# A change to a kernel

A Trainium2 kernel in Tile for eight cores. Each change is traced through the code before it is run; then its result is given, and at the end why.

## The inputs

From the reference program:

~~~python
kernel_name = 'mk_flamingo_gated_d1_seqx_r8_bae4a1'
~~~

The reference program's inputs, by name, type and shape, before any split over the cores:

~~~text
x: bfloat16 [8, 128, 256]
ctx_2048: bfloat16 [8, 128, 256]
g_xattn: bfloat16 [1]
g_ffn: bfloat16 [1]
L0_xattn_ssm_kernel: bfloat16 [16, 256]
L0_xattn_D: bfloat16 [16]
L0_ffn_w_gate: bfloat16 [1024, 256]
L0_ffn_w_up: bfloat16 [1024, 256]
L0_ffn_w_down: bfloat16 [256, 1024]
~~~

## The kernel

This version passes the check below.

~~~python
import concourse.bass as bass
from concourse import mybir
from concourse.libnrt import PhysicalAddress, get_dma_mask_from_physical
from concourse.masks import make_identity
from concourse.replica_groups import logical_to_physical_core_id
BF = mybir.dt.bfloat16
F16 = mybir.dt.float16
F32 = mybir.dt.float32
U16 = mybir.dt.uint16
ALU = mybir.AluOpType
ACT = mybir.ActivationFunctionType
AX = mybir.AxisListType
WOFF = 130.0
AOFF = 1536.0
EPS = 1e-5
def input_shard_spec():
    ax = ("core_a", "core_b", "hbm")
    return {
        "x": (None, ax, None),
        "ctx_2048": (None, ax, None),
        "L0_xattn_ssm_kernel": (ax, None),
        "L0_xattn_D": (ax,),
    }
def kernel(tc, ins, outs):
    with tc.sbuf_pool(name="sb", bufs=1) as sb, \
            tc.psum_pool(name="psA", bufs=4) as psA, \
            tc.psum_pool(name="psT", bufs=2) as psT, \
            tc.psum_pool(name="psB", bufs=1) as psB:
        with tc.manual_schedule():
            y, every, col, cc = body(tc, ins, sb, psA, psT, psB)
        finish(tc, outs[0], y, every, col, cc)
def body(tc, ins, sb, psA, psT, psB):
    nc = tc.nc
    V, S, G, T = nc.vector, nc.scalar, nc.gpsimd, nc.tensor
    def st(shape, dt, name):
        return sb.tile(shape, dt, name=name)
    kp = st([1, 2, 384], BF, "kp")
    xr = st([128, 256], BF, "xr")
    kr = st([128, 256], BF, "kr")
    gg = st([128, 4], BF, "gg")
    M = st([128, 2, 256], BF, "M")
    wT = [st([128, 2, 1024], BF, "wgT"), st([128, 2, 1024], BF, "wuT"), st([128, 8, 256], BF, "wdT")]
    wnames = ["L0_ffn_w_gate", "L0_ffn_w_up", "L0_ffn_w_down"]
    ident = st([128, 128], BF, "ident")
    G.dma_start(out=kr[:], in_=ins["ctx_2048"][:, :, :].rearrange("b m l -> m b l"))
    make_identity(nc, ident[:])
    G.dma_start(out=gg[:, 2:4], in_=ins["L0_xattn_D"][:].partition_broadcast(128))
    def load_w(k, hf):
        nc.sync.dma_start_transpose(out=wT[k][:, :, hf * 512:(hf + 1) * 512],
                                    in_=ins[wnames[k]][hf * 512:(hf + 1) * 512, :])
    V.memset(kp[:, :, 0:128], 0.0)
    nc.sync.dma_start(out=xr[:], in_=ins["x"][:, :, :].rearrange("b m l -> m b l"))
    nc.sync.dma_start(out=kp[0:1, :, 128:384], in_=ins["L0_xattn_ssm_kernel"][:, :].unsqueeze(0))
    nc.sync.dma_start(out=gg[:, 0:1], in_=ins["g_xattn"][:].partition_broadcast(128))
    load_w(0, 0)
    kap = kp[:, :, :]
    for h in range(2):
        nc.sync.dma_start(out=M[:, h, :], in_=bass.AP(
            kap.tensor, kap.offset + 128 + 384 * h, [list(kap.ap[0]), [-1, 128], [1, 256]]))
    load_w(0, 1)
    load_w(1, 0)
    load_w(1, 1)
    for hf in range(2):
        nc.sync.dma_start_transpose(out=wT[2][:, :, hf * 128:(hf + 1) * 128],
                                    in_=ins[wnames[2]][hf * 128:(hf + 1) * 128, :])
    identh = st([128, 128], F16, "identh")
    ones = st([128, 128], F32, "ones")
    cst = st([128, 5], F32, "cst")
    onec = st([128, 1], BF, "onec")
    negc = st([128, 1], BF, "negc")
    tg = st([128, 2], F32, "tg")
    wu_ = st([128, 1], F32, "wu_")
    dsc = st([128, 2], F32, "dsc")
    C = st([128, 2, 257], BF, "C")
    Dd = st([128, 2, 128], BF, "Dd")
    wsrc = st([128, 512], BF, "wsrc")
    V.memset(cst[:, 0:1], -0.5)
    V.memset(cst[:, 1:2], -WOFF)
    V.memset(cst[:, 2:3], -AOFF)
    V.memset(cst[:, 3:4], AOFF)
    V.memset(cst[:, 4:5], WOFF)
    S.activation(wu_[:], cst[:, 0:1], ACT.Sigmoid)
    V.memset(wsrc[:], 0.0)
    V.memset(negc[:], -WOFF)
    V.memset(onec[:], 1.0)
    V.memset(ones[:], 1.0 / 262144.0)
    V.memset(C[:], -1.0 / 256.0)
    V.memset(C[:, :, 256:257], 1.0 / 256.0)
    misc = psB.tile([128, 16], F32, name="misc")
    def warm(n, cols=128):
        wrm = psA.tile([128, 512], F32, name="Y", tag="Y")
        for _ in range(n):
            T.matmul(wrm[:, 0:cols], lhsT=wsrc[:, 0:128], rhs=wsrc[:, 0:cols], start=True, stop=True)
    warm(6, 256)
    s6 = st([128, V.BN_STATS_DIM], F32, "s6")
    mv1 = st([128, V.BN_AGGR_DIM], F32, "mv1")
    rs1 = st([128, 1], F32, "rs1")
    rt1 = st([128, 1], F32, "rt1")
    kT = st([128, 2, 128], BF, "kT")
    xTr = st([128, 2, 128], BF, "xTr")
    qT = st([128, 2, 128], BF, "qT")
    qn = st([128, 256], BF, "qn")
    kv = st([128, 2, 2, 8, 8, 8], BF, "kv")
    for lb in range(2):
        V.tensor_tensor(out=C[:, lb, lb * 128:(lb + 1) * 128], in0=C[:, lb, lb * 128:(lb + 1) * 128], in1=ident[:], op=ALU.add)
    V.tensor_copy(identh[:], ident[:])
    V.bn_stats(s6[:], xr[:])
    xTp = psT.tile([128, 2, 128], BF, name="tp", tag="tp")
    for s in range(2):
        T.transpose(xTp[:, s, :], xr[:, s * 128:(s + 1) * 128], ident[:])
    warm(2)
    kTp = psT.tile([128, 2, 128], BF, name="tp", tag="tp")
    for s in range(2):
        T.transpose(kTp[:, s, :], kr[:, s * 128:(s + 1) * 128], ident[:])
    V.bn_aggr(mv1[:], s6[:])
    V.tensor_copy(xTr[:], xTp[:])
    S.copy(kT[:], kTp[:])
    S.activation(tg[:, 0:1], gg[:, 0:1], ACT.Tanh)
    S.copy(dsc[:], gg[:, 2:4])
    for hh in range(2):
        S.activation(Dd[:, hh, :], ident[:], ACT.Copy, scale=dsc[:, hh:hh + 1])
    G.tensor_scalar(out=rs1[:], in0=mv1[:, 1:2], scalar1=1.0, scalar2=EPS, op0=ALU.mult, op1=ALU.add)
    G.tensor_tensor(out=rs1[:], in0=rs1[:], in1=cst[:, 0:1], op=ALU.pow)
    G.tensor_tensor(out=rt1[:], in0=rs1[:], in1=tg[:, 0:1], op=ALU.mult)
    warm(4)
    def mk_kv(E, s, h):
        a = kT[:, s, h * 64:(h + 1) * 64].rearrange("p (i b) -> p i b", i=8)
        E.tensor_tensor(
            out=kv[:, s, h], in0=a.unsqueeze(2).to_broadcast([128, 8, 8, 8]),
            in1=a.unsqueeze(1).to_broadcast([128, 8, 8, 8]), op=ALU.mult)
    x1 = psB.tile([128, 257], F32, name="x1")
    mk_kv(V, 0, 0)
    for s in range(2):
        T.matmul(x1[:], lhsT=xTr[:, s, :], rhs=C[:, s, :], start=(s == 0), stop=False)
    V.tensor_scalar(out=qn[:], in0=xr[:], scalar1=mv1[:, 0:1], scalar2=rt1[:], op0=ALU.subtract, op1=ALU.mult)
    mk_kv(V, 0, 1)
    mk_kv(G, 1, 1)
    G.dma_start(out=gg[:, 1:2], in_=ins["g_ffn"][:].partition_broadcast(128))
    every = st([128, 8, 256], BF, "every")
    P = st([128, 2, 8, 2, 64], BF, "P")
    Y = {}
    qTp = psT.tile([128, 2, 128], BF, name="tp", tag="tp")
    warm(6)
    for s in range(2):
        T.transpose(qTp[:, s, :], qn[:, s * 128:(s + 1) * 128], ident[:])
    def y_mm(lb, h):
        Y[lb, h] = psA.tile([128, 8, 8, 8], F32, name="Y", tag="Y")
        T.matmul(Y[lb, h][:], lhsT=Dd[:, h, :], rhs=kv[:, lb, h], start=True, stop=False)
        if lb:
            T.matmul(Y[1, h][:], lhsT=M[:, h, 128:256], rhs=kv[:, 0, h], start=False, stop=False)
        T.matmul(Y[lb, h][:], lhsT=M[:, h, 0:128], rhs=kv[:, lb, h], start=False, stop=True)
    y_mm(0, 0)
    y_mm(0, 1)
    part = st([128, 6], F32, "part")
    junk = st([128, 2048], BF, "junk")
    junk2 = st([128, 256], BF, "junk2")
    wq = [st([128, 2, 1024], BF, "wgq"), st([128, 2, 1024], BF, "wuq"), st([128, 8, 256], BF, "wdq")]
    ws = [st([128, 1], F32, f"ws{k}") for k in range(3)]
    wi = [st([128, 1], F32, f"wi{k}") for k in range(3)]
    wv = [st([128, 2048], BF, f"wv{k}") for k in range(3)]
    wa = st([128, 1024], BF, "wa")
    wflat = [wT[k][:].rearrange("p a b -> p (a b)") for k in range(3)]
    qflat = [wq[k][:].rearrange("p a b -> p (a b)") for k in range(3)]
    def absum(k, hf):
        n = wT[k].shape[2] // 2
        a = wT[k][:, :, hf * n:(hf + 1) * n]
        o = junk[:, hf * 1024:(hf + 1) * 1024].rearrange("p (a b) -> p a b", a=a.shape[1])
        S.activation(o, a, ACT.Abs, accum_out=part[:, 2 * k + hf:2 * k + hf + 1])
    def tot_mm(k):
        T.matmul(misc[:, 2 * k:2 * k + 2], lhsT=ones[:], rhs=part[:, 2 * k:2 * k + 2], start=True, stop=True)
    def tot_scale(k):
        V.tensor_scalar(out=ws[k][:], in0=misc[:, 2 * k:2 * k + 1], scalar1=misc[:, 2 * k + 1:2 * k + 2], scalar2=EPS,
                        op0=ALU.add, op1=ALU.add)
    def tot_recip(k):
        V.reciprocal(wi[k][:], ws[k][:])
    def round_(k, E=None, lo=0, hi=2048):
        (E or V).tensor_scalar(out=wv[k][:, lo:hi], in0=wflat[k][:, lo:hi], scalar1=wi[k][:], scalar2=WOFF, op0=ALU.mult, op1=ALU.add)
    def clip_(k, E=None, c=None, n=None):
        o, i = wq[k][:], wv[k][:].rearrange("p (a b) -> p a b", a=2)
        if c is not None:
            o, i = o[:, c, :], i[:, c, :]
        else:
            o, i = o[:, :, n * 512:(n + 1) * 512], i[:, :, n * 512:(n + 1) * 512]
        (E or V).tensor_scalar(out=o, in0=i, scalar1=WOFF - 1, scalar2=WOFF + 1, op0=ALU.max, op1=ALU.min)
    def qmult(lb, h, i0=0, i1=8, src=None):
        q = qT[:, lb, h * 64:(h + 1) * 64].rearrange("p (i b) -> p i b", i=8)[:, i0:i1]
        V.tensor_tensor(out=P[:, lb, i0:i1, h, :].rearrange("p i (j b) -> p i j b", j=8),
                        in0=(src if src is not None else Y[lb, h])[:, i0:i1],
                        in1=q.unsqueeze(2).to_broadcast([128, i1 - i0, 8, 8]), op=ALU.mult)
    def x1_mm(lb, i0=0, i1=8, last=False):
        for i in range(i0, i1):
            T.matmul(x1[:], lhsT=P[:, lb, i].rearrange("p h x -> p (h x)"), rhs=C[:, lb, :],
                     start=False, stop=(last and i == i1 - 1))
    absum(0, 0)
    V.tensor_copy(qT[:], qTp[:])
    mk_kv(V, 1, 0)
    y_mm(1, 0)
    y_mm(1, 1)
    qmult(0, 0)
    absum(0, 1)
    tot_mm(0)
    qmult(0, 1)
    x1_mm(0)
    qmult(1, 0, 0, 5)
    absum(1, 0)
    tot_scale(0)
    qmult(1, 1, 0, 5)
    tot_recip(0)
    round_(0, G, 0, 1024)
    x1_mm(1, 0, 5)
    qmult(1, 0, 5, 8)
    qmult(1, 1, 5, 8)
    round_(0, V, 1024, 2048)
    clip_(0, c=1)
    x1_mm(1, 5, 8, last=True)
    absum(1, 1)
    rs2 = st([128, 1], F32, "rs2")
    ssq = st([128, 1], F32, "ssq")
    mean = st([128, 1], F32, "mean")
    x1s = st([128, 256], F32, "x1s")
    am = st([128, 1], F32, "am")
    am2 = st([128, 1], F32, "am2")
    a2 = st([128, 1], F32, "a2")
    sx = st([128, 1], F32, "sx")
    xq = st([128, 256], F16, "xq")
    xT = st([128, 2, 128], BF, "xT")
    V.tensor_reduce(out=am[:], in_=x1[:, 0:256], axis=AX.X, op=ALU.max, apply_absolute_value=True)
    V.tensor_scalar(out=am2[:], in0=am[:], scalar1=EPS ** 1.5, scalar2=1.0 / 127.0, op0=ALU.max, op1=ALU.mult)
    V.reciprocal(a2[:], am2[:])
    S.activation(junk2[:], x1[:, 0:256], ACT.Square, accum_out=ssq[:])
    absum(2, 0)
    V.tensor_scalar(out=xq[:], in0=x1[:, 0:256], scalar1=a2[:], scalar2=AOFF, op0=ALU.mult, op1=ALU.add)
    tot_mm(1)
    tot_scale(1)
    clip_(0, c=0)
    warm(16)
    xqp = psT.tile([128, 2, 128], F16, name="tp", tag="tp")
    for s in range(2):
        T.transpose(xqp[:, s, :], xq[:, s * 128:(s + 1) * 128], identh[:])
    tot_recip(1)
    V.tensor_scalar(out=xT[:], in0=xqp[:], scalar1=AOFF, scalar2=None, op0=ALU.subtract)
    warm(2)
    G.tensor_scalar(out=rs2[:], in0=ssq[:], scalar1=1.0 / 256.0, scalar2=EPS, op0=ALU.mult, op1=ALU.add)
    G.tensor_tensor(out=rs2[:], in0=rs2[:], in1=cst[:, 0:1], op=ALU.pow)
    round_(1)
    fg = st([128, 1], F32, "fg")
    fu = st([128, 1], F32, "fu")
    fi = st([128, 1], F32, "fi")
    cu = st([128, 1], F32, "cu")
    bg = st([128, 1], F32, "bg")
    G.tensor_tensor(out=sx[:], in0=am2[:], in1=rs2[:], op=ALU.mult)
    G.tensor_tensor(out=fg[:], in0=sx[:], in1=ws[0][:], op=ALU.mult)
    for c in range(2):
        T.matmul(misc[:, 8:9], lhsT=xT[:, c, :], rhs=negc[:], start=(c == 0), stop=(c == 1))
    S.activation(bg[:], misc[:, 8:9], ACT.Identity, scale=fg[:])
    S.copy(cu[:], misc[:, 8:9])
    G.tensor_tensor(out=fu[:], in0=sx[:], in1=ws[1][:], op=ALU.mult)
    h = st([128, 2, 512], F32, "h")
    sig = st([128, 2, 512], F32, "sig")
    gps, ups = [], []
    def ffn_mm(k, n, lst):
        p = psA.tile([128, 512], F32, name="Y", tag="Y")
        for c in range(2):
            T.matmul(p[:], lhsT=xT[:, c, :], rhs=wq[k][:, c, n * 512:(n + 1) * 512], start=(c == 0), stop=(c == 1))
        lst.append(p)
    ffn_mm(0, 0, gps)
    ffn_mm(0, 1, gps)
    S.activation(sig[:, 0, :], gps[0][:], ACT.Sigmoid, bias=bg[:], scale=fg[:])
    clip_(1, n=0)
    clip_(1, n=1)
    S.activation(sig[:, 1, :], gps[1][:], ACT.Sigmoid, bias=bg[:], scale=fg[:])
    ffn_mm(1, 0, ups)
    V.tensor_scalar(out=wa[:].bitcast(U16).rearrange("p (a b) -> p a b", a=8), in0=wT[2][:, :, 128:256].bitcast(U16),
                    scalar1=0x7FFF, scalar2=None, op0=ALU.bitwise_and)
    ffn_mm(1, 1, ups)
    for k in range(8):
        T.matmul(misc[:, 6:7], lhsT=wa[:, k * 128:(k + 1) * 128], rhs=onec[:], start=(k == 0), stop=(k == 7))
    S.copy(part[:, 5:6], misc[:, 6:7])
    tot_mm(2)
    S.activation(tg[:, 1:2], gg[:, 1:2], ACT.Tanh)
    S.copy(mean[:], x1[:, 256:257])
    S.activation(x1s[:], x1[:, 0:256], ACT.Identity, bias=mean[:])
    hm = st([128, 2], F32, "hm")
    hs = st([128, 1], F32, "hs")
    ah = st([128, 1], F32, "ah")
    fl = st([128, 1], F32, "fl")
    V.reciprocal(fi[:], fu[:])
    G.tensor_scalar(out=fl[:], in0=fi[:], scalar1=EPS, scalar2=1.0, op0=ALU.mult, op1=ALU.mult)
    for n in range(2):
        V.scalar_tensor_tensor(out=h[:, n, :], in0=ups[n][:], scalar=cu[:], in1=sig[:, n, :], op0=ALU.add, op1=ALU.mult)
    tot_scale(2)
    tot_recip(2)
    round_(2, G, 0, 1024)
    S.activation(wv[2][:, 1024:2048], wflat[2][:, 1024:2048], ACT.Identity, scale=wi[2][:], bias=cst[:, 4:5])
    V.tensor_reduce(out=hm[:, 0:1], in_=h[:].rearrange("p a b -> p (a b)"), axis=AX.X, op=ALU.max, apply_absolute_value=True)
    V.tensor_scalar(out=hs[:], in0=hm[:, 0:1], scalar1=fl[:], scalar2=1.0 / 127.0, op0=ALU.max, op1=ALU.mult)
    V.reciprocal(ah[:], hs[:])
    for hf in range(2):
        S.activation(qflat[2][:, hf * 1024:(hf + 1) * 1024], wv[2][:, hf * 1024:(hf + 1) * 1024], ACT.Sign, bias=cst[:, 1:2])
    col = tc.collective(replica_groups=[list(range(8))], shared_outs=[every[:]], sems=1)
    cc = col.__enter__()
    c1 = st([128, 1], F32, "c1")
    c2 = st([128, 1], F32, "c2")
    c3 = st([128, 1], F32, "c3")
    G.tensor_tensor(out=c1[:], in0=fu[:], in1=ws[2][:], op=ALU.mult)
    G.tensor_tensor(out=c2[:], in0=c1[:], in1=tg[:, 1:2], op=ALU.mult)
    G.tensor_tensor(out=c3[:], in0=c2[:], in1=hs[:], op=ALU.mult)
    hq = st([128, 8, 128], F16, "hq")
    hT = st([128, 8, 128], BF, "hT")
    dn = psB.tile([128, 257], F32, name="x1")[:, 0:256]
    V.tensor_scalar(out=hq[:, 0:4, :].rearrange("p a b -> p (a b)"), in0=h[:, 0, :], scalar1=ah[:], scalar2=AOFF,
                    op0=ALU.mult, op1=ALU.add)
    V.tensor_scalar(out=hq[:, 4:8, :].rearrange("p a b -> p (a b)"), in0=h[:, 1, :], scalar1=ah[:], scalar2=AOFF,
                    op0=ALU.mult, op1=ALU.add)
    warm(30)
    for n in range(2):
        hp = psT.tile([128, 4, 128], F16, name="tp", tag="tp")
        for k in range(4):
            T.transpose(hp[:, k, :], hq[:, n * 4 + k, :], identh[:])
        V.tensor_scalar(out=hT[:, n * 4:(n + 1) * 4, :], in0=hp[:], scalar1=AOFF, scalar2=None, op0=ALU.subtract)
    for c in range(8):
        T.matmul(dn, lhsT=hT[:, c, :], rhs=wq[2][:, c, :], start=(c == 0), stop=(c == 7))
    y = st([128, 256], BF, "y")[:]
    V.scalar_tensor_tensor(out=y, in0=dn, scalar=c3[:], in1=x1s[:], op0=ALU.mult, op1=ALU.add)
    return y, every, col, cc
def finish(tc, out, y, every, col, cc):
    nc = tc.nc
    ov = out[:, :, :].rearrange("b (r m) l -> m b r l", r=8)
    (recv,) = cc.sems
    for arm in tc.SwitchCoreId([mybir.EngineType.Pool, mybir.EngineType.SP], n=128):
        me = arm.logical % 8
        cores = [PhysicalAddress.from_phys(logical_to_physical_core_id(arm.logical - me + r, 0), node_id=0)
                 for r in range(8)]
        masks = [get_dma_mask_from_physical(p.phys, cores[0].phys) for p in cores]
        cc.remote_dma(every[:, me, :], y, remote_sem=recv, pid=cores[0].pnc, routing_id=cores[0].rid,
                      dma_engine_mask=masks[me])
        if me == 0:
            cc.wait_inc(recv, sum(bin(m).count("1") for m in masks), acquire=[every[:]])
            nc.sync.dma_start(out=ov, in_=every[:])
    col.__exit__(None, None, None)
~~~

## The check

Each version is built for the chip and then run in the instruction-level simulator with its race detector on. The run must end, and the outputs must be finite and agree with the reference within bounds. A version can fail by a data race, a semaphore race, a deadlock, NaN or inf, wrong values, a read of memory that it has not written, or a refusal by the build. The simulator fills memory that was never written with NaN and refuses most reads of bytes that still belong to an earlier tile. Tile gives a tile its slot at its first write; tiles of one tag take their slots in the order in which the code first writes them, while other ready work may be reordered; a deadlock over slots is found when the kernel is built.

## Change 1, to the kernel above

~~~diff
--- before.py
+++ after.py
@@ -34,7 +34,7 @@
     V, S, G, T = nc.vector, nc.scalar, nc.gpsimd, nc.tensor
     def st(shape, dt, name):
         return sb.tile(shape, dt, name=name)
-    kp = st([1, 2, 384], BF, "kp")
+    kp = st([1, 384], BF, "kp")
     xr = st([128, 256], BF, "xr")
     kr = st([128, 256], BF, "kr")
     gg = st([128, 4], BF, "gg")
@@ -42,27 +42,32 @@
     wT = [st([128, 2, 1024], BF, "wgT"), st([128, 2, 1024], BF, "wuT"), st([128, 8, 256], BF, "wdT")]
     wnames = ["L0_ffn_w_gate", "L0_ffn_w_up", "L0_ffn_w_down"]
     ident = st([128, 128], BF, "ident")
+    kern = ins["L0_xattn_ssm_kernel"]
+    kern0 = kern[:, :]
+    kap = kp[:, :]
+    V.memset(kp[:, 0:128], 0.0)
+    nc.sync.dma_start(out=xr[:], in_=ins["x"][:, :, :].rearrange("b m l -> m b l"))
     G.dma_start(out=kr[:], in_=ins["ctx_2048"][:, :, :].rearrange("b m l -> m b l"))
+    S.dma_start(out=kp[0:1, 128:384], in_=kern[0:1, :])
+    S.dma_start(out=gg[:, 2:4], in_=ins["L0_xattn_D"][:].partition_broadcast(128))
+    mr = st([128, 256], BF, "mr")
+    G.dma_start(out=mr[:], in_=bass.AP(kern0.tensor, kern0.offset + 129, [[1, 128], [1, 256]]))
     make_identity(nc, ident[:])
-    G.dma_start(out=gg[:, 2:4], in_=ins["L0_xattn_D"][:].partition_broadcast(128))
+    mask = st([128, 128], BF, "mask")
+    V.memset(mask[:], 1.0)
+    G.affine_select(out=mask[:], in_=mask[:], compare_op=ALU.is_ge, fill=0.0, base=0,
+                    pattern=[[1, 128]], channel_multiplier=-1)
+    G.dma_start(out=gg[:, 0:1], in_=ins["g_xattn"][:].partition_broadcast(128))
     def load_w(k, hf):
-        nc.sync.dma_start_transpose(out=wT[k][:, :, hf * 512:(hf + 1) * 512],
-                                    in_=ins[wnames[k]][hf * 512:(hf + 1) * 512, :])
-    V.memset(kp[:, :, 0:128], 0.0)
-    nc.sync.dma_start(out=xr[:], in_=ins["x"][:, :, :].rearrange("b m l -> m b l"))
-    nc.sync.dma_start(out=kp[0:1, :, 128:384], in_=ins["L0_xattn_ssm_kernel"][:, :].unsqueeze(0))
-    nc.sync.dma_start(out=gg[:, 0:1], in_=ins["g_xattn"][:].partition_broadcast(128))
+        n = 128 if k == 2 else 512
+        nc.sync.dma_start_transpose(out=wT[k][:, :, hf * n:(hf + 1) * n],
+                                    in_=ins[wnames[k]][hf * n:(hf + 1) * n, :])
     load_w(0, 0)
-    kap = kp[:, :, :]
-    for h in range(2):
-        nc.sync.dma_start(out=M[:, h, :], in_=bass.AP(
-            kap.tensor, kap.offset + 128 + 384 * h, [list(kap.ap[0]), [-1, 128], [1, 256]]))
+    nc.sync.dma_start(out=M[:, 0, :], in_=bass.AP(kap.tensor, kap.offset + 128, [list(kap.ap[0]), [-1, 128], [1, 256]]))
     load_w(0, 1)
-    load_w(1, 0)
-    load_w(1, 1)
-    for hf in range(2):
-        nc.sync.dma_start_transpose(out=wT[2][:, :, hf * 128:(hf + 1) * 128],
-                                    in_=ins[wnames[2]][hf * 128:(hf + 1) * 128, :])
+    for k in range(1, 3):
+        for hf in range(2):
+            load_w(k, hf)
     identh = st([128, 128], F16, "identh")
     ones = st([128, 128], F32, "ones")
     cst = st([128, 5], F32, "cst")
@@ -74,6 +79,7 @@
     C = st([128, 2, 257], BF, "C")
     Dd = st([128, 2, 128], BF, "Dd")
     wsrc = st([128, 512], BF, "wsrc")
+    xch = st([128, 128], BF, "xch")
     V.memset(cst[:, 0:1], -0.5)
     V.memset(cst[:, 1:2], -WOFF)
     V.memset(cst[:, 2:3], -AOFF)
@@ -105,52 +111,66 @@
         V.tensor_tensor(out=C[:, lb, lb * 128:(lb + 1) * 128], in0=C[:, lb, lb * 128:(lb + 1) * 128], in1=ident[:], op=ALU.add)
     V.tensor_copy(identh[:], ident[:])
     V.bn_stats(s6[:], xr[:])
+    V.bn_aggr(mv1[:], s6[:])
+    V.tensor_scalar(out=rt1[:], in0=mv1[:, 1:2], scalar1=EPS, scalar2=None, op0=ALU.add)
+    G.tensor_tensor(out=rs1[:], in0=rt1[:], in1=cst[:, 0:1], op=ALU.pow)
+    kTp = psT.tile([128, 2, 128], BF, name="tp", tag="tp")
+    for s in range(2):
+        T.transpose(kTp[:, s, :], kr[:, s * 128:(s + 1) * 128], ident[:])
     xTp = psT.tile([128, 2, 128], BF, name="tp", tag="tp")
     for s in range(2):
         T.transpose(xTp[:, s, :], xr[:, s * 128:(s + 1) * 128], ident[:])
-    warm(2)
-    kTp = psT.tile([128, 2, 128], BF, name="tp", tag="tp")
-    for s in range(2):
-        T.transpose(kTp[:, s, :], kr[:, s * 128:(s + 1) * 128], ident[:])
-    V.bn_aggr(mv1[:], s6[:])
-    V.tensor_copy(xTr[:], xTp[:])
-    S.copy(kT[:], kTp[:])
+    warm(3)
+    Mp = psA.tile([128, 512], F32, name="Y", tag="Y")
+    T.matmul(Mp[:, 0:256], lhsT=xch[:], rhs=mr[:], start=True, stop=False)
+    V.tensor_copy(kT[:], kTp[:])
+    S.copy(xch[:], ident[:, ::-1])
+    S.copy(dsc[:], gg[:, 2:4])
+    for hh in (1, 0):
+        S.activation(Dd[:, hh, :], ident[:], ACT.Copy, scale=dsc[:, hh:hh + 1])
+    T.matmul(Mp[:, 0:128], lhsT=ident[:], rhs=Dd[:, 1, :], start=False, stop=True)
+    S.copy(M[:, 1, 128:256], Mp[:, 128:256])
+    S.copy(xTr[:], xTp[:])
     S.activation(tg[:, 0:1], gg[:, 0:1], ACT.Tanh)
-    S.copy(dsc[:], gg[:, 2:4])
-    for hh in range(2):
-        S.activation(Dd[:, hh, :], ident[:], ACT.Copy, scale=dsc[:, hh:hh + 1])
-    G.tensor_scalar(out=rs1[:], in0=mv1[:, 1:2], scalar1=1.0, scalar2=EPS, op0=ALU.mult, op1=ALU.add)
-    G.tensor_tensor(out=rs1[:], in0=rs1[:], in1=cst[:, 0:1], op=ALU.pow)
-    G.tensor_tensor(out=rt1[:], in0=rs1[:], in1=tg[:, 0:1], op=ALU.mult)
-    warm(4)
     def mk_kv(E, s, h):
         a = kT[:, s, h * 64:(h + 1) * 64].rearrange("p (i b) -> p i b", i=8)
         E.tensor_tensor(
             out=kv[:, s, h], in0=a.unsqueeze(2).to_broadcast([128, 8, 8, 8]),
             in1=a.unsqueeze(1).to_broadcast([128, 8, 8, 8]), op=ALU.mult)
     x1 = psB.tile([128, 257], F32, name="x1")
-    mk_kv(V, 0, 0)
-    for s in range(2):
-        T.matmul(x1[:], lhsT=xTr[:, s, :], rhs=C[:, s, :], start=(s == 0), stop=False)
-    V.tensor_scalar(out=qn[:], in0=xr[:], scalar1=mv1[:, 0:1], scalar2=rt1[:], op0=ALU.subtract, op1=ALU.mult)
     mk_kv(V, 0, 1)
-    mk_kv(G, 1, 1)
+    mk_kv(G, 0, 0)
+    mk_kv(G, 1, 0)
     G.dma_start(out=gg[:, 1:2], in_=ins["g_ffn"][:].partition_broadcast(128))
+    V.tensor_scalar(out=qn[:], in0=xr[:], scalar1=mv1[:, 0:1], scalar2=rs1[:], op0=ALU.subtract, op1=ALU.mult)
+    V.tensor_tensor(out=M[:, 1, 0:128], in0=Mp[:, 0:128], in1=mask[:], op=ALU.mult)
+    mk_kv(V, 1, 1)
     every = st([128, 8, 256], BF, "every")
     P = st([128, 2, 8, 2, 64], BF, "P")
     Y = {}
+    def y_new(lb, h):
+        Y[lb, h] = psA.tile([128, 8, 8, 8], F32, name="Y", tag="Y")
+    def y_d(lb, h, start):
+        T.matmul(Y[lb, h][:], lhsT=Dd[:, h, :], rhs=kv[:, lb, h], start=start, stop=False)
+    def y_off(h, start):
+        T.matmul(Y[1, h][:], lhsT=M[:, h, 128:256], rhs=kv[:, 0, h], start=start, stop=False)
+    def y_m(lb, h, start=False):
+        T.matmul(Y[lb, h][:], lhsT=M[:, h, 0:128], rhs=kv[:, lb, h], start=start, stop=True)
+    y_new(0, 1)
     qTp = psT.tile([128, 2, 128], BF, name="tp", tag="tp")
-    warm(6)
     for s in range(2):
         T.transpose(qTp[:, s, :], qn[:, s * 128:(s + 1) * 128], ident[:])
-    def y_mm(lb, h):
-        Y[lb, h] = psA.tile([128, 8, 8, 8], F32, name="Y", tag="Y")
-        T.matmul(Y[lb, h][:], lhsT=Dd[:, h, :], rhs=kv[:, lb, h], start=True, stop=False)
-        if lb:
-            T.matmul(Y[1, h][:], lhsT=M[:, h, 128:256], rhs=kv[:, 0, h], start=False, stop=False)
-        T.matmul(Y[lb, h][:], lhsT=M[:, h, 0:128], rhs=kv[:, lb, h], start=False, stop=True)
-    y_mm(0, 0)
-    y_mm(0, 1)
+    y_m(0, 1, True)
+    y_new(1, 1)
+    y_off(1, True)
+    y_m(1, 1)
+    for s in range(2):
+        T.matmul(x1[:], lhsT=xTr[:, s, :], rhs=C[:, s, :], start=(s == 0), stop=False)
+    y_new(0, 0)
+    y_d(0, 0, True)
+    y_m(0, 0)
+    y_new(1, 0)
+    y_off(0, True)
     part = st([128, 6], F32, "part")
     junk = st([128, 2048], BF, "junk")
     junk2 = st([128, 256], BF, "junk2")
@@ -192,28 +212,29 @@
             T.matmul(x1[:], lhsT=P[:, lb, i].rearrange("p h x -> p (h x)"), rhs=C[:, lb, :],
                      start=False, stop=(last and i == i1 - 1))
     absum(0, 0)
-    V.tensor_copy(qT[:], qTp[:])
-    mk_kv(V, 1, 0)
-    y_mm(1, 0)
-    y_mm(1, 1)
-    qmult(0, 0)
+    V.tensor_scalar(out=qT[:], in0=qTp[:], scalar1=tg[:, 0:1], scalar2=None, op0=ALU.mult)
+    qmult(0, 1)
+    qmult(0, 0, 0, 4)
+    x1_mm(0, 0, 2)
+    y_d(1, 0, False)
+    y_m(1, 0)
+    qmult(0, 0, 4, 8)
+    x1_mm(0, 2, 8)
+    qmult(1, 1)
     absum(0, 1)
+    qmult(1, 0, 0, 5)
+    x1_mm(1, 0, 2)
     tot_mm(0)
-    qmult(0, 1)
-    x1_mm(0)
-    qmult(1, 0, 0, 5)
-    absum(1, 0)
+    x1_mm(1, 2, 5)
+    qmult(1, 0, 5, 8)
     tot_scale(0)
-    qmult(1, 1, 0, 5)
     tot_recip(0)
     round_(0, G, 0, 1024)
-    x1_mm(1, 0, 5)
-    qmult(1, 0, 5, 8)
-    qmult(1, 1, 5, 8)
     round_(0, V, 1024, 2048)
+    x1_mm(1, 5, 8, last=True)
+    absum(1, 0)
+    absum(1, 1)
     clip_(0, c=1)
-    x1_mm(1, 5, 8, last=True)
-    absum(1, 1)
     rs2 = st([128, 1], F32, "rs2")
     ssq = st([128, 1], F32, "ssq")
     mean = st([128, 1], F32, "mean")
@@ -231,15 +252,19 @@
     absum(2, 0)
     V.tensor_scalar(out=xq[:], in0=x1[:, 0:256], scalar1=a2[:], scalar2=AOFF, op0=ALU.mult, op1=ALU.add)
     tot_mm(1)
+    warm(10)
+    xqp = psT.tile([128, 2, 128], F16, name="tp", tag="tp")
+    for s in range(2):
+        T.transpose(xqp[:, s, :], xq[:, s * 128:(s + 1) * 128], identh[:])
+    clip_(0, c=0)
     tot_scale(1)
-    clip_(0, c=0)
-    warm(16)
-    xqp = psT.tile([128, 2, 128], F16, name="tp", tag="tp")
-    for s in range(2):
-        T.transpose(xqp[:, s, :], xq[:, s * 128:(s + 1) * 128], identh[:])
+    V.tensor_scalar(out=wa[:].bitcast(U16).rearrange("p (a b) -> p a b", a=8), in0=wT[2][:, :, 128:256].bitcast(U16),
+                    scalar1=0x7FFF, scalar2=None, op0=ALU.bitwise_and)
     tot_recip(1)
     V.tensor_scalar(out=xT[:], in0=xqp[:], scalar1=AOFF, scalar2=None, op0=ALU.subtract)
-    warm(2)
+    for k in range(8):
+        T.matmul(misc[:, 6:7], lhsT=wa[:, k * 128:(k + 1) * 128], rhs=onec[:], start=(k == 0), stop=(k == 7))
+    S.copy(part[:, 5:6], misc[:, 6:7])
     G.tensor_scalar(out=rs2[:], in0=ssq[:], scalar1=1.0 / 256.0, scalar2=EPS, op0=ALU.mult, op1=ALU.add)
     G.tensor_tensor(out=rs2[:], in0=rs2[:], in1=cst[:, 0:1], op=ALU.pow)
     round_(1)
@@ -255,48 +280,44 @@
     S.activation(bg[:], misc[:, 8:9], ACT.Identity, scale=fg[:])
     S.copy(cu[:], misc[:, 8:9])
     G.tensor_tensor(out=fu[:], in0=sx[:], in1=ws[1][:], op=ALU.mult)
-    h = st([128, 2, 512], F32, "h")
+    h = st([128, 1024], F16, "h")
+    ha = st([128, 1024], F16, "ha")
     sig = st([128, 2, 512], F32, "sig")
     gps, ups = [], []
+    hs = st([128, 1], F32, "hs")
+    ah = st([128, 1], F32, "ah")
+    fl = st([128, 1], F32, "fl")
     def ffn_mm(k, n, lst):
         p = psA.tile([128, 512], F32, name="Y", tag="Y")
         for c in range(2):
             T.matmul(p[:], lhsT=xT[:, c, :], rhs=wq[k][:, c, n * 512:(n + 1) * 512], start=(c == 0), stop=(c == 1))
         lst.append(p)
     ffn_mm(0, 0, gps)
+    tot_mm(2)
     ffn_mm(0, 1, gps)
     S.activation(sig[:, 0, :], gps[0][:], ACT.Sigmoid, bias=bg[:], scale=fg[:])
     clip_(1, n=0)
+    tot_scale(2)
     clip_(1, n=1)
+    tot_recip(2)
+    V.reciprocal(fi[:], fu[:])
     S.activation(sig[:, 1, :], gps[1][:], ACT.Sigmoid, bias=bg[:], scale=fg[:])
     ffn_mm(1, 0, ups)
-    V.tensor_scalar(out=wa[:].bitcast(U16).rearrange("p (a b) -> p a b", a=8), in0=wT[2][:, :, 128:256].bitcast(U16),
-                    scalar1=0x7FFF, scalar2=None, op0=ALU.bitwise_and)
     ffn_mm(1, 1, ups)
-    for k in range(8):
-        T.matmul(misc[:, 6:7], lhsT=wa[:, k * 128:(k + 1) * 128], rhs=onec[:], start=(k == 0), stop=(k == 7))
-    S.copy(part[:, 5:6], misc[:, 6:7])
-    tot_mm(2)
+    G.tensor_scalar(out=fl[:], in0=fi[:], scalar1=EPS, scalar2=1.0 / 127.0, op0=ALU.mult, op1=ALU.mult)
+    round_(2, G, 0, 1024)
+    for n in range(2):
+        V.scalar_tensor_tensor(out=h[:, n * 512:(n + 1) * 512], in0=ups[n][:], scalar=cu[:], in1=sig[:, n, :],
+                               op0=ALU.add, op1=ALU.mult)
+    S.activation(wv[2][:, 1024:2048], wflat[2][:, 1024:2048], ACT.Identity, scale=wi[2][:], bias=cst[:, 4:5])
+    V.tensor_scalar(out=ha[:].bitcast(U16), in0=h[:].bitcast(U16), scalar1=0x7FFF, scalar2=None, op0=ALU.bitwise_and)
+    V.tensor_scalar(out=ha[:], in0=ha[:], scalar1=1.0 / 127.0, scalar2=fl[:], op0=ALU.mult, op1=ALU.max, accum_out=hs[:])
+    V.reciprocal(ah[:], hs[:])
+    for hf in range(2):
+        S.activation(qflat[2][:, hf * 1024:(hf + 1) * 1024], wv[2][:, hf * 1024:(hf + 1) * 1024], ACT.Sign, bias=cst[:, 1:2])
     S.activation(tg[:, 1:2], gg[:, 1:2], ACT.Tanh)
     S.copy(mean[:], x1[:, 256:257])
     S.activation(x1s[:], x1[:, 0:256], ACT.Identity, bias=mean[:])
-    hm = st([128, 2], F32, "hm")
-    hs = st([128, 1], F32, "hs")
-    ah = st([128, 1], F32, "ah")
-    fl = st([128, 1], F32, "fl")
-    V.reciprocal(fi[:], fu[:])
-    G.tensor_scalar(out=fl[:], in0=fi[:], scalar1=EPS, scalar2=1.0, op0=ALU.mult, op1=ALU.mult)
-    for n in range(2):
-        V.scalar_tensor_tensor(out=h[:, n, :], in0=ups[n][:], scalar=cu[:], in1=sig[:, n, :], op0=ALU.add, op1=ALU.mult)
-    tot_scale(2)
-    tot_recip(2)
-    round_(2, G, 0, 1024)
-    S.activation(wv[2][:, 1024:2048], wflat[2][:, 1024:2048], ACT.Identity, scale=wi[2][:], bias=cst[:, 4:5])
-    V.tensor_reduce(out=hm[:, 0:1], in_=h[:].rearrange("p a b -> p (a b)"), axis=AX.X, op=ALU.max, apply_absolute_value=True)
-    V.tensor_scalar(out=hs[:], in0=hm[:, 0:1], scalar1=fl[:], scalar2=1.0 / 127.0, op0=ALU.max, op1=ALU.mult)
-    V.reciprocal(ah[:], hs[:])
-    for hf in range(2):
-        S.activation(qflat[2][:, hf * 1024:(hf + 1) * 1024], wv[2][:, hf * 1024:(hf + 1) * 1024], ACT.Sign, bias=cst[:, 1:2])
     col = tc.collective(replica_groups=[list(range(8))], shared_outs=[every[:]], sems=1)
     cc = col.__enter__()
     c1 = st([128, 1], F32, "c1")
@@ -308,9 +329,9 @@
     hq = st([128, 8, 128], F16, "hq")
     hT = st([128, 8, 128], BF, "hT")
     dn = psB.tile([128, 257], F32, name="x1")[:, 0:256]
-    V.tensor_scalar(out=hq[:, 0:4, :].rearrange("p a b -> p (a b)"), in0=h[:, 0, :], scalar1=ah[:], scalar2=AOFF,
+    V.tensor_scalar(out=hq[:, 0:4, :].rearrange("p a b -> p (a b)"), in0=h[:, 0:512], scalar1=ah[:], scalar2=AOFF,
                     op0=ALU.mult, op1=ALU.add)
-    V.tensor_scalar(out=hq[:, 4:8, :].rearrange("p a b -> p (a b)"), in0=h[:, 1, :], scalar1=ah[:], scalar2=AOFF,
+    V.tensor_scalar(out=hq[:, 4:8, :].rearrange("p a b -> p (a b)"), in0=h[:, 512:1024], scalar1=ah[:], scalar2=AOFF,
                     op0=ALU.mult, op1=ALU.add)
     warm(30)
     for n in range(2):
~~~

### Trace

1. The diff, hunk by hunk.
   - `kp` becomes `[1, 384]`, holding only kernel row 0. The loads are re-queued, with `S.dma_start` for `kp` and `gg[:, 2:4]`. New tile `mr` is loaded from DRAM with offset 129, and new tile `mask` uses `affine_select`. `load_w` gains the `k == 2` case, and only `M[:, 0, :]` is loaded by the SP DMA.
   - New tile `xch` `[128, 128]` BF.
   - Front end: `bn_aggr` earlier, `rt1` on V, `rs1` on G, transposes of `kr` before `xr`, new PSUM tile `Mp` (tag "Y"), an `xch` product, `Dd` order (1, 0), the copy of `M[:, 1, 128:256]`, and new `kv` engines. `y_mm` splits into `y_new`, `y_d`, `y_off`, `y_m`.
   - Middle: `qT` is scaled by `tg`, and the `qmult` and `x1_mm` calls are re-sliced.
   - Down-weight sum `wa` moves earlier. `h` becomes F16, `ha` is new, and `hs` comes from `accum_out`.
   - Tail: `hq` reads flat slices of `h`.

2. `mr` bounds and meaning. The source is `[[1, 128], [1, 256]]` at offset 129, so element (p, l) is flat index 129 + p + l. The old `kp` shape gave two rows of 256, so flat size 512. The last index is 129 + 127 + 255 = 511, inside. Exchanging p with 127 - p gives 256 + l - p, which is row 1 at l - p when l >= p. For l < p it is a tail value of row 0, finite, and must be masked. `mask` keeps `l - p >= 0` through `pattern=[[1, 128]], channel_multiplier=-1`. Only columns 0:128 can have l < p, and those are exactly the ones multiplied by `mask`. The arithmetic closes, provided `xch` holds the reversed identity when it is used.

3. Who writes `xch` before that use? Code order in the front end is:
   - `xch = st([128, 128], BF, "xch")`, with no memset after it;
   - `T.matmul(Mp[:, 0:256], lhsT=xch[:], rhs=mr[:], start=True, stop=False)`;
   - `V.tensor_copy(kT[:], kTp[:])`;
   - `S.copy(xch[:], ident[:, ::-1])`.

   The only write of `xch` in the printed code is the `S.copy`, and it comes after the matmul. Is there another writer, a loop that wraps round, or a helper? `body` is straight-line, `warm` reads `wsrc`, and `make_identity` takes `ident`. No other line names `xch`.

4. Could dependency tracking turn the later copy into the matmul's producer? Dependencies follow the access history in the order the instructions are traced. When the matmul is traced, `xch` has no earlier write, so there is no read-after-write edge. The later `S.copy` is a write after a read, so any edge points from matmul to copy, the opposite of what the values need. The engines run independent streams, and nothing else holds the TensorE instruction for that copy. A tile has its slot only at its first write, so at this read `xch` owns no written bytes. The read is of memory never written under that name, on every schedule. This is a failure.

5. What would follow if the run went past it? The stationary operand would be NaN fill, `Mp` would be NaN, and `M[:, 1, :]` and every head-1 product would carry it. That comes later than the read itself.

6. `Mp` accumulation. The second matmul `T.matmul(Mp[:, 0:128], lhsT=ident[:], rhs=Dd[:, 1, :], start=False, stop=True)` lies in the columns the first wrote, in the same bank, so the written-bits are set and it adds. `Dd[:, 1, :]` is written just above by S, and `dsc` before it. The diagonal passes the mask. This closes.

7. Tag "Y", four slots. First writes are: warm tiles, `Mp`, then Y(0,1), Y(1,1), Y(0,0), Y(1,0). Y(1,0) reuses the slot of `Mp`. The last reads of `Mp` are `S.copy(M[:, 1, 128:256], ...)` and the V multiply by `mask`, both coded before `y_new(1, 0)`, and neither waits on Y(1,0). No slot cycle there. Tag "tp" has two slots: `qTp` takes the slot of `kTp`, freed by the V copy to `kT`.

8. Y groups. Y(0,1): `y_m(0, 1, True)`, one matmul, with D already in `M`. Y(1,1): `y_off(1, True)` then `y_m(1, 1)`. Y(0,0): `y_d` then `y_m`. Y(1,0): `y_off(0, True)`, later `y_d(1, 0, False)`, `y_m(1, 0)`. Each takes a whole bank (512 fp32), so no start flag clears another group. The `kv` slices needed are written by V or G in earlier lines: (0,1) and (1,1) by V, (0,0) and (1,0) by G, in SBUF only.

9. `x1_mm` slices. `x1_mm(0, 0, 2)` needs P rows i = 0, 1 for both heads: `qmult(0, 1)` and `qmult(0, 0, 0, 4)` precede it. `x1_mm(0, 2, 8)` follows `qmult(0, 0, 4, 8)`. `x1_mm(1, 0, 2)` and `x1_mm(1, 2, 5)` follow `qmult(1, 1)` and `qmult(1, 0, 0, 5)`; the last range follows `qmult(1, 0, 5, 8)`. The seed matmul with `start=(s == 0)` precedes all of them. This closes.

10. Gate scaling. `qn` now uses `rs1` only, and `qT` is scaled by `tg[:, 0:1]`. After the transpose the partition is l within a block rather than m, but the gate is loaded with `partition_broadcast` from one value, so the column is the same on every partition. This closes.

11. Sums in `misc`. `part[:, 5:6]` is written after the `wa` matmuls, `part[:, 4:5]` by `absum(2, 0)`, and both precede `tot_mm(2)`. Its start clears bits over the bank, but no group in `misc` is open at that line, and the Trainium skill's PSUM page states that data stay when bits are cleared. This closes.

12. Range of `h` in F16. The up sum is at most 127 x 256 = 32512 in magnitude and the sigmoid at most 1, below the F16 maximum. `hs` is the max over |h|/127 and `fl`, where `fl` now contains the 1/127; this equals the old expression up to rounding, if the accumulator reduces with `op1`. The printed lines do not show that convention, and the verdict does not need it.

13. Weighing. The read of `xch` in the `Mp` matmul precedes its sole write, certain on every schedule, and is met near the start of the kernel. NaN spread is its consequence. A stop at build time for a tile with no slot is a less direct reading of the same fault. The forecast is a read of memory never written.

Verdict before the run: it reads memory that it has not written, or goes out of bounds (chance of passing: 3 in 100).

### Result

The version read memory that it had not written, or went out of bounds.

~~~text
concourse.bass_interp.WorkerFailure: Worker process crashed during simulation: 1 (exit code 1), 2 (exit code 1), 3 (exit code 1), 4 (exit code 1), 5 (exit code 1), 6 (exit code 1), 7 (exit code 1), 8 (exit code 1)
Worker 1 raised RuntimeError: Attempt to read data for sbuf tensor xch_150 (id: 28) accessed memory that's uninitialized
(The other workers' errors are in this exception's `raised`, and on stderr.)
~~~

## Trying a fix

Steps 3 and 4 found this fault: the message's SBUF tensor xch is the lhsT of the first Mp matmul, traced before its only writer. A repair must supply the reversed identity first; moving the S.copy above the matmul does so and leaves the order within each engine unchanged.

~~~diff
--- before.py
+++ after.py
@@ -123,7 +123,7 @@
     warm(3)
     Mp = psA.tile([128, 512], F32, name="Y", tag="Y")
+    S.copy(xch[:], ident[:, ::-1])
     T.matmul(Mp[:, 0:256], lhsT=xch[:], rhs=mr[:], start=True, stop=False)
     V.tensor_copy(kT[:], kTp[:])
-    S.copy(xch[:], ident[:, ::-1])
     S.copy(dsc[:], gg[:, 2:4])
     for hh in (1, 0):
~~~

The matmul now has a read-after-write edge on the copy, which needs only ident, so no wait cycle arises and no tile is added. Mp then holds row 1 of the kernel at the right shift. What the first fault may have hidden is numerical: D rounded into M in BF, h in F16, and accum_out assumed to reduce by maximum. These are modest risks, so a pass is likely. Chance of passing: 88 in 100.

The patched version passed the check.

The run confirms that with the copy above the matmul the check passes; the patched version was not run on a chip. The patch cures the fault: the matmul now waits for the reversed identity, which its values need. It gives up no part of the change, and the order within each engine is as before. The try's sentence that `Mp` holds row 1 is right only where l >= p: for l < p `Mp` holds the tail of row 0, as step 2 says, and the multiply by `mask` keeps that out of `M`. The forecast's doubts on rounding and `accum_out` are met for the check's inputs and bounds only; no run tested those hunks alone.

## Why change 1 failed

The deciding rule is the check's: a plain matmul's read of an SBUF operand never written is refused. Tile takes producers from its tracking of accesses in program order, so a writer coded below its reader gives that reader nothing to wait for. Before the change there was no exchange matrix: both heads of `M` came by SP DMA from `kp`, whose writes stood above.

A chip would be harmed too (not run): the stationary operand would be stale SBUF bytes, so `Mp` and both parts of `M[:, 1, :]` would be wrong.

The trace in hindsight. Steps 3 and 4 decided it, and they hold. Step 7's order of first writes in tag "Y" matches the code; the transposes into `qTp` between `Mp` and Y(0,1) write a tile of the other tag, "tp". The patched version's pass shows no deadlock over step 7's slots and, for the check's inputs and bounds, supports step 12's reading of `accum_out`, since the patch leaves both untouched. Step 12 had rested on an unprinted convention, and said so.

To carry over. When a change adds a scratch tile and reorders work across engines, find the first read of the new tile in code order and check that its writer stands above it, since Tile takes its producers from that order.
